# Relational graph layer: typed edge gather, weighted mean, layer norms, feed-forward

A Trainium2 kernel in Tile, and a series of changes to it. Each change is traced through the code, then its result is given.

A first section normalizes `x`, transposes it into `hT`, writes one message table per relation to DRAM, and sums weights for degrees and for the two outer node blocks. A second section gathers message rows per edge tile on GpSimd, scales them on ScalarE and VectorE, and sums them per node block on TensorE, while the outer blocks are summed from whole table chunks. Each block then goes through a layer norm, a transpose into `x1T` (which shares tag `T` with `hT`), and a feed-forward stage through `gT`. `Plan` simulates engines and buffer units, and `emit` issues the operations in planned order; Tile adds the semaphores and the slot waits. A fallback under `tc.If` recomputes the edge sums and the stages after them when an edge lies outside its planned window.

## The inputs

The reference program's inputs, by name, type and shape:

~~~text
x: float32 [625, 512]
src: int32 [20625]
dst: int32 [20625]
edge_type_4: int32 [20625]
edge_weight: float32 [20625]
L0_gnn_W_self: float32 [512, 512]
L0_gnn_b_self: float32 [512]
L0_gnn_W_rel: float32 [4, 512, 512]
L0_gnn_b_rel: float32 [4, 512]
L0_gnn_ln1_g: float32 [512]
L0_gnn_ln1_b: float32 [512]
L0_gnn_ln2_g: float32 [512]
L0_gnn_ln2_b: float32 [512]
L0_gnn_W_ffn1: float32 [512, 1024]
L0_gnn_b_ffn1: float32 [1024]
L0_gnn_W_ffn2: float32 [1024, 512]
L0_gnn_b_ffn2: float32 [512]
~~~

## The kernel

This version passes the check below.

~~~python
from contextlib import ExitStack
import math
import concourse.bass as bass
import concourse.tile as tile
from concourse import mybir
from concourse.masks import make_identity
from concourse._compat import with_exitstack
F32 = mybir.dt.float32
F32R = mybir.dt.float32r
I32 = mybir.dt.int32
BF16 = mybir.dt.bfloat16
AF = mybir.ActivationFunctionType
ALU = mybir.AluOpType
P = 128
class EdgePlan:
    def __init__(self, n_nodes, n_tiles, n_free, nb):
        per_node = 1.0 + n_free / n_nodes
        def edge_of(node, sign):
            q = min(node, n_nodes) / n_nodes
            return node * per_node + sign * (4.0 * math.sqrt(n_free * q * (1.0 - q)) + 1.0)
        self.window = []
        for j in range(n_tiles):
            lo = max((n for n in range(n_nodes) if edge_of(n, 1) <= j * P), default=0)
            hi = min((n for n in range(n_nodes) if edge_of(n, -1) > j * P + P - 1), default=n_nodes)
            self.window.append((lo, hi))
        self.s1, self.s8 = round(P / per_node), round(8 * P / per_node)
        starts = [self.s8 * (j // 8) + self.s1 * (j % 8) for j in range(n_tiles)]
        self.base = min(w[0] - s for w, s in zip(self.window, starts))
        self.width = max(w[1] - s for w, s in zip(self.window, starts)) - self.base
        self.starts = [s + self.base for s in starts]
        self.blocks = [[b for b in range(nb) if lo < (b + 1) * P and hi > b * P] for lo, hi in self.window]
class Plan:
    class Op:
        pass
    def __init__(self, buffers):
        self.buffers, self.ops = dict(buffers), []
    def op(self, engine, us, fn, after=(), take=(), give=(), lag=0.08, rank=None, order=False):
        o = Plan.Op()
        o.engine, o.us, o.fn, o.take, o.give, o.lag, o.rank = engine, us, fn, list(take), list(give), lag, rank
        if engine == "PE":
            o.lag = max(lag, 0.25)
        o.after = [(a, a.us if order and a.engine == engine else a.us + (0.0 if a.engine == engine == "PE" else a.lag))
                   for a in after if a is not None]
        o.n, o.at, o.nexts = len(self.ops), None, []
        for a, _ in o.after:
            a.nexts.append(o)
        self.ops.append(o)
        return o
    def emit(self):
        for o in reversed(self.ops):
            o.tail = o.us + o.lag + max((b.tail for b in o.nexts), default=0.0)
        order = self.times()
        for o in order:
            if o.fn:
                o.fn()
    def times(self):
        left, order, t = list(self.ops), [], 0.0
        free, buffers, back = {"POOL": 3.8}, dict(self.buffers), []
        key = lambda o: (o.rank if o.rank else (4, -o.tail), o.n)
        while left:
            for e in [e for e in back if e[0] <= t + 1e-6]:
                back.remove(e)
                buffers[e[1]] += 1
            can = {}
            for o in left:
                if free.get(o.engine, 0.0) > t + 1e-6 or any(buffers[k] < o.take.count(k) for k in o.take):
                    continue
                if any(a.at is None or a.at + d > t + 1e-6 for a, d in o.after):
                    continue
                if o.engine not in can or key(o) < key(can[o.engine]):
                    can[o.engine] = o
            for o in can.values():
                if any(buffers[k] < o.take.count(k) for k in o.take):
                    continue
                o.at = t
                for k in o.take:
                    buffers[k] -= 1
                back += [(t + o.us + o.lag, k) for k in o.give]
                free[o.engine] = t + o.us
                left.remove(o)
                order.append(o)
            if not can:
                times = [e[0] for e in back] + list(free.values())
                times += [max(a.at + d for a, d in o.after) for o in left
                          if o.after and all(a.at is not None for a, _ in o.after)]
                t = min(x for x in times if x > t + 1e-6)
        return order
@with_exitstack
def gnn_layer(ctx, tc, x, edges, w_self, w_rel, w_ffn1, w_ffn2, rows_in, bf1_in, out, n_edges):
    nc = tc.nc
    N, D = out.shape
    R = w_rel.shape[0]
    F = w_ffn1.shape[1]
    NT = edges.shape[2]
    NB = -(-N // P)
    NP = NB * P
    KD = D // P
    KF = F // P
    EPS = 1e-5
    ep = EdgePlan(N, NT, n_edges - N, NB)
    plan = ep.blocks
    NC = R * NB
    HOTS = 4
    OUTER = (0, NB - 1)
    tiles_of = {b: [j for j in range(NT) if plan[j] == [b]] for b in OUTER}
    outer = [(b, tiles_of[b][0], len(tiles_of[b])) for b in OUTER]
    def window(b, j):
        return max(ep.window[j][0], b * P), min(ep.window[j][1], (b + 1) * P)
    PE, DVE, ACT = mybir.EngineType.PE, mybir.EngineType.DVE, mybir.EngineType.Activation
    const = ctx.enter_context(tc.tile_pool(name="const", bufs=1))
    work = ctx.enter_context(tc.tile_pool(name="work", bufs=2))
    dram = ctx.enter_context(tc.tile_pool(name="dram", bufs=1, space=bass.MemoryType.DRAM))
    ps = ctx.enter_context(tc.tile_pool(name="ps", bufs=4, space=bass.MemoryType.PSUM))
    ps_acc = ctx.enter_context(tc.tile_pool(name="ps_acc", bufs=3, space=bass.MemoryType.PSUM))
    ps_one = ctx.enter_context(tc.tile_pool(name="ps_one", bufs=1, space=bass.MemoryType.PSUM))
    early_stack = ctx.enter_context(ExitStack())
    early = early_stack.enter_context(tc.tile_pool(name="early", bufs=1))
    xs = const.tile([P, NB, D], F32, name="xs")
    brel_bc = early.tile([P, R * D], F32, name="brel_bc")
    rows = const.tile([P, 6 * D], F32, name="rows")
    ed = const.tile([P, 4, NT], I32, name="ed")
    ws_sb = const.tile([P, KD, D], F32, name="ws_sb")
    bf1 = const.tile([P, KF], F32, name="bf1")
    w1_sb = const.tile([P, KD, F], F32, name="w1_sb")
    w2_sb = const.tile([P, KF, D], F32, name="w2_sb")
    def load_x(b0, b1):
        nc.sync.dma_start(xs[:, b0:b1, :], x[b0 * P:b1 * P, :].rearrange("(b p) d -> p b d", p=P))
    def load_wr(r, ks=((0, KD),)):
        wr_sb.setdefault(r, None)
        if wr_sb[r] is None:
            wr_sb[r] = early.tile([P, KD, D], F32, tag="wr", name=f"wr_{r}", bufs=2)
        for k0, k1 in ks:
            nc.sync.dma_start(wr_sb[r][:, k0:k1, :],
                              w_rel[r, k0 * P:k1 * P, :].rearrange("(k p) n -> p k n", p=P))
    wr_sb = {}
    def load_rows(to, n0, n1):
        nc.sync.dma_start(to, bass.AP(tensor=rows_in.tensor, offset=rows_in.offset + n0,
                                      ap=[[0, P], [1, n1 - n0]]))
    load_x(0, 1)
    load_wr(0, [(0, 1)])
    load_x(1, 2)
    load_wr(0, [(1, 2)])
    load_x(2, 3)
    load_wr(0, [(2, 4)])
    load_rows(brel_bc[:, :D], 0, D)
    load_x(3, NB)
    nc.sync.dma_start(ed, edges)
    load_rows(brel_bc[:, D:], D, R * D)
    load_wr(1)
    load_rows(rows, R * D, (R + 6) * D)
    def later_loads(r):
        if r == 0:
            load_wr(2)
            nc.sync.dma_start(ws_sb, w_self.rearrange("(k p) n -> p k n", p=P))
            nc.sync.dma_start(bf1, bf1_in)
        if r == 1:
            load_wr(3)
            nc.sync.dma_start(w1_sb, w_ffn1.rearrange("(k p) f -> p k f", p=P))
        if r == 2:
            nc.sync.dma_start(w2_sb, w_ffn2.rearrange("(k p) n -> p k n", p=P))
    bself_bc, g1_bc, b1_bc, g2_bc, b2_bc, bf2_bc = (
        rows[:, i * D:(i + 1) * D] for i in range(6))
    zeros = const.tile([P, D], BF16, name="zeros")
    nc.vector.memset(zeros, 0.0)
    ident = const.tile([P, P], F32, name="ident")
    make_identity(nc, ident)
    ones = const.tile([P, 1], F32, name="ones")
    nc.vector.memset(ones, 1.0)
    gelu_of = const.tile([P, 1], F32, name="gelu_of")
    half = const.tile([P, 1], F32, name="half")
    nc.vector.memset(half, -0.5)
    rs_col = const.tile([P, 1], F32, name="rs_col")
    nc.vector.memset(rs_col, -8192.0)
    node_row = const.tile([P, NP], F32, name="node_row")
    nc.gpsimd.iota(node_row, pattern=[[1, NP]], base=0, channel_multiplier=0,
                   allow_small_or_imprecise_dtypes=True)
    def variance(in_, name):
        st = work.tile([P, 6], F32, tag="bn", name=f"st_{name}", bufs=HOTS)
        nc.vector.bn_stats(st, in_)
        return aggregate(st, name)
    def aggregate(st, name):
        mv = work.tile([P, 2], F32, tag="mv", name=f"mv_{name}", bufs=HOTS)
        nc.vector.bn_aggr(mv, st)
        t = work.tile([P, 3], F32, tag="rs", name=f"rs_{name}", bufs=HOTS)
        nc.vector.tensor_scalar(t[:, 0:1], mv[:, 1:2], EPS, None, op0=ALU.add)
        return mv[:, 0:1], t
    RS = -8192.0
    def rsqrt_pow(t, scale):
        v, y = t[:, 0:1], t[:, 1:2]
        nc.gpsimd.tensor_tensor(y, v, half, op=ALU.pow)
        if scale:
            nc.gpsimd.tensor_tensor(y, y, rs_col, op=ALU.mult)
        return y
    def turn(in_, name, n=KD):
        p = ps.tile([P, KD, P], F32, tag="ps", name=f"tp_{name}")
        for k in range(n):
            nc.tensor.transpose(p[:, k, :], in_[:, k * P:(k + 1) * P], ident)
        return p
    def transposed(dest, in_, i, name):
        n = dest.shape[1]
        nc.scalar.copy(dest[:, :, i * P:(i + 1) * P], turn(in_, name, n)[:, :n, :])
    z = const.tile([P, NB, D], F32, name="z")
    hT = const.tile([P, KD, NP], F32, tag="T", name="hT")
    def pre_norm(i, mean, t):
        rstd = rsqrt_pow(t, False)
        nb_ = work.tile([P, 1], F32, tag="nb", name=f"nb_{i}", bufs=4)
        nc.vector.tensor_scalar(nb_, mean, rstd, -1.0, op0=ALU.mult, op1=ALU.mult)
        for c in (slice(0, D // 2), slice(D // 2, D)) if i == 0 else (slice(0, D),):
            nc.scalar.activation(z[:, i, c], xs[:, i, c], AF.Relu, bias=nb_, scale=rstd)
    table = dram.tile([R * NP, D], F32, name="table")
    KEPT = 5
    kept = {}
    def table_rows(r, i, between=None):
        p = ps.tile([P, D], F32, tag="ps", name=f"pt_{r}_{i}")
        for k in range(KD):
            if k == KD // 2 and between:
                between()
            nc.tensor.matmul(p, hT[:, k, i * P:(i + 1) * P], wr_sb[r][:, k, :],
                             start=(k == 0), stop=(k == KD - 1))
        c = r * NB + i
        if c >= NC - KEPT:
            m = kept[c] = const.tile([P, D], F32, name=f"m_{c}")
        else:
            m = early.tile([P, D], F32, tag="msg", name=f"m_{c}", bufs=3)
        nc.vector.tensor_add(m, p, brel_bc[:, r * D:(r + 1) * D])
        row0 = r * NP + i * P
        nc.sync.dma_start(table[row0:row0 + P, :], m)
    def self_part(i):
        p = []
        def half_of(k0):
            if k0 == 0:
                p.append(ps.tile([P, D], F32, tag="ps", name=f"pz_{i}"))
            for k in range(k0, k0 + KD // 2):
                nc.tensor.matmul(p[0], hT[:, k, i * P:(i + 1) * P], ws_sb[:, k, :],
                                 start=(k == 0), stop=(k == KD - 1))
        def done():
            nc.vector.tensor_add(z[:, i, :], p[0], z[:, i, :])
            nc.sync.dma_start(z_kept[i * P:(i + 1) * P, :], z[:, i, :])
        return (lambda: half_of(0)), (lambda: half_of(KD // 2)), done
    z_kept = dram.tile([NP, D], F32, name="z_kept")
    fl = const.tile([P, 3, NT], F32, name="fl")
    src_f, dst_f, typ_f = fl[:, 0, :], fl[:, 1, :], fl[:, 2, :]
    wgt = ed[:, 3, :].bitcast(F32)
    row_i = const.tile([P, NT], I32, name="row_i")
    n_out = const.tile([1, 1], I32, name="n_out")
    lim = early.tile([P, 4, NT], F32, name="lim")
    limits = []
    for j in range(NT):
        b0, b1 = plan[j][0], plan[j][-1]
        limits.append(window(b0, j) if b0 == b1 and b0 in OUTER else (b0 * P, (b1 + 1) * P))
    def set_limits(a):
        j0 = 0
        for j in range(1, NT + 1):
            if j == NT or limits[j][a] != limits[j0][a]:
                nc.gpsimd.memset(lim[:, a, j0:j], float(limits[j0][a]))
                j0 = j
    def edge_columns():
        nc.vector.scalar_tensor_tensor(row_i, typ_f, float(NP), src_f, op0=ALU.mult, op1=ALU.add)
    def count_outside():
        nc.vector.tensor_tensor(lim[:, 0, :], dst_f, lim[:, 0, :], op=ALU.is_lt)
        nc.vector.tensor_tensor(lim[:, 1, :], dst_f, lim[:, 1, :], op=ALU.is_ge)
        nc.vector.tensor_scalar(lim[:, 3, :], lim[:, 2, :], float(ep.width), None, op0=ALU.is_ge)
        nc.vector.tensor_scalar(lim[:, 2, :], lim[:, 2, :], 0.0, None, op0=ALU.is_lt)
        cnt = const.tile([P, 1], F32, name="cnt")
        nc.vector.reduce_sum(cnt, lim.rearrange("p a t -> p (a t)"), axis=mybir.AxisListType.X)
        def total():
            pcnt = ps.tile([P, D], F32, tag="ps", name="pcnt")
            nc.tensor.matmul(pcnt[0:1, 0:1], cnt, ones, start=True, stop=True)
            nc.vector.tensor_copy(n_out, pcnt[0:1, 0:1])
        return total
    NE = sum(n for _, _, n in outer)
    GW = D // NC
    outer_tiles = [(b, j) for b, j0, n in outer for j in range(j0, j0 + n)]
    bank_of = []
    for b, j in outer_tiles:
        lo, hi = window(b, j)
        if not bank_of or bank_of[-1][0] != b or hi - bank_of[-1][1] > GW:
            bank_of.append([b, lo, hi])
        else:
            bank_of.append(bank_of[-1])
            bank_of[-1][2] = hi
    key = early.tile([P, 3, NE], F32, name="key")
    sums_w = {}
    key_row = early.tile([P, GW * NC], F32, name="key_row")
    nc.gpsimd.iota(key_row, pattern=[[1, GW * NC]], base=0, channel_multiplier=0,
                   allow_small_or_imprecise_dtypes=True)
    w2 = early.tile([P, 2, NE], F32R, name="w2")
    def outer_columns():
        ki = key[:, 0:2, :].bitcast(I32)
        nc.vector.tensor_copy(fl, ed[:, 0:3, :])
        k = 0
        for b, j0, n in outer:
            to, at = slice(k, k + n), slice(j0, j0 + n)
            nc.vector.tensor_scalar(ki[:, 0, to], ed[:, 0, at], P - 1, None, op0=ALU.bitwise_and)
            nc.vector.tensor_scalar(ki[:, 1, to], ed[:, 0, at], 7, None, op0=ALU.logical_shift_right)
            nc.vector.tensor_scalar(key[:, 2, to], lim[:, 0, at], float(b * P), None, op0=ALU.max)
            nc.vector.tensor_sub(key[:, 2, to], dst_f[:, at], key[:, 2, to])
            nc.vector.tensor_copy(w2[:, 0, to], wgt[:, at])
            nc.vector.tensor_sub(w2[:, 1, to], wgt[:, at], w2[:, 0, to].bitcast(F32))
            k += n
        nc.vector.tensor_copy(key[:, 0:2, :], ki)
        k = 0
        for _, j0, n in outer:
            to, at = slice(k, k + n), slice(j0, j0 + n)
            nc.vector.scalar_tensor_tensor(key[:, 1, to], typ_f[:, at], float(NB), key[:, 1, to],
                                           op0=ALU.mult, op1=ALU.add)
            k += n
        nc.vector.scalar_tensor_tensor(key[:, 1, :], key[:, 2, :], float(NC), key[:, 1, :],
                                       op0=ALU.mult, op1=ALU.add)
    bank = []
    def empty_bank(k):
        b, n0, n1 = bank_of[k]
        p, t = bank[-1], early.tile([P, D], F32, tag="sum", name=f"sum_{b}_{n0}", bufs=3)
        if b not in sums_w:
            sums_w[b] = const.tile([P, NC, P], F32, name=f"sums_w{b}")
            for a, e in ((0, n0 - b * P), (max(bk[2] for bk in bank_of if bk[0] == b) - b * P, P)):
                for a_ in range(a, e, GW):
                    n = min(GW, e - a_)
                    nc.scalar.activation(sums_w[b][:, :, a_:a_ + n], key_row[:, :NC * n].rearrange(
                        "p (c n) -> p c n", c=NC), AF.Copy, scale=0.0)
            both = n0
        else:
            m0, both, t_ = sums[-1]
            nc.vector.tensor_add(t[:, :(both - n0) * NC], p[:, :(both - n0) * NC],
                                 t_[:, (n0 - m0) * NC:(both - m0) * NC])
        sums.append((n0, n1, t))
        if n1 > both:
            nc.scalar.copy(t[:, (both - n0) * NC:(n1 - n0) * NC], p[:, (both - n0) * NC:(n1 - n0) * NC])
        end = bank_of[k + 1][1] if k + 1 < NE and bank_of[k + 1][0] == b else n1
        nc.scalar.copy(sums_w[b][:, :, n0 - b * P:end - b * P].rearrange("p c n -> p n c"),
                       t[:, :(end - n0) * NC].rearrange("p (n c) -> p n c", c=NC))
    sums = []
    def first_of_bank(k):
        return k == 0 or bank_of[k - 1] is not bank_of[k]
    def outer_hots(k0, n):
        oh = early.tile([P, 2, P], F32, tag="os", name=f"os_{k0}", bufs=2)
        ohw = early.tile([P, 2, 2, P], F32R, tag="ohw", name=f"ohw_{k0}", bufs=OH)
        nc.vector.tensor_tensor(oh[:, :n, :], key[:, 0, k0:k0 + n].unsqueeze(2).to_broadcast([P, n, P]),
                                node_row[:, :P].unsqueeze(1).to_broadcast([P, n, P]), op=ALU.is_equal)
        ows = []
        for k in range(k0, k0 + n):
            b, j = outer_tiles[k]
            lo, hi = window(b, j)
            if first_of_bank(k):
                hi = bank_of[k][2]
            for part in range(2):
                nc.scalar.activation(ohw[:, k - k0, part, :], oh[:, k - k0, :], AF.Copy,
                                     scale=w2[:, part, k:k + 1].bitcast(F32))
            ow = early.tile([P, GW * NC], F32R, tag="od", name=f"od_{k}", bufs=OD)
            nc.vector.tensor_scalar(ow[:, :(hi - lo) * NC], key_row[:, :(hi - lo) * NC], key[:, 1, k:k + 1],
                                    None, op0=ALU.is_equal)
            ows.append(ow)
        return k0, n, ohw, ows
    def outer_sums(k0, n, ohw, ows):
        for k, ow in zip(range(k0, k0 + n), ows):
            _, n0, n1 = bank_of[k]
            lo, hi = window(*outer_tiles[k])
            last = k + 1 == NE or first_of_bank(k + 1)
            if first_of_bank(k):
                bank.append(ps_acc.tile([P, D], F32, tag="acc", name=f"bank_{k}"))
            for part in range(2):
                start = part == 0 and first_of_bank(k)
                end = n1 if start else hi
                nc.tensor.matmul(bank[-1][:, (lo - n0) * NC:(end - n0) * NC], ohw[:, k - k0, part, :],
                                 ow[:, :(end - lo) * NC], start=start, stop=(last and part == 1))
            if last:
                empty_bank(k)
    rdeg = const.tile([P, NB], F32, name="rdeg")
    W = ep.width
    starts = early.tile([P, -(-NT // 8), 8], F32, name="starts")
    nc.gpsimd.iota(starts, pattern=[[ep.s8, -(-NT // 8)], [ep.s1, 8]], base=ep.base, channel_multiplier=0,
                   allow_small_or_imprecise_dtypes=True)
    dst_mod = const.tile([P, NT], F32, name="dst_mod")
    mod_i = early.tile([P, NT], I32, name="mod_i")
    def degree_columns():
        nc.vector.tensor_sub(lim[:, 2, :], dst_f, starts.rearrange("p a b -> p (a b)")[:, :NT])
        rel = early.tile([P, NT], BF16, name="rel")
        nc.vector.tensor_copy(rel, lim[:, 2, :])
        row_w = const.tile([P, W], BF16, name="row_w")
        nc.vector.tensor_copy(row_w, node_row[:, :W])
        w3 = const.tile([P, NT, 3], BF16, name="w3")
        rest = early.tile([P, NT], F32, name="rest")
        nc.vector.tensor_copy(w3[:, :, 0], wgt)
        nc.vector.tensor_sub(rest, wgt, w3[:, :, 0])
        nc.vector.tensor_copy(w3[:, :, 1], rest)
        nc.vector.tensor_sub(w3[:, :, 2], rest, w3[:, :, 1])
        nc.vector.tensor_scalar(mod_i, ed[:, 1, :], P - 1, None, op0=ALU.bitwise_and)
        nc.vector.tensor_copy(dst_mod, mod_i)
        return rel, row_w, w3
    def degree_hots(j0, nj, rel, row_w, w3):
        oc = work.tile([P, nj, W], BF16, tag="oc", name=f"oc_{j0}", bufs=HOTS)
        nc.vector.tensor_tensor(oc, rel[:, j0:j0 + nj].unsqueeze(2).to_broadcast([P, nj, W]),
                                row_w.unsqueeze(1).to_broadcast([P, nj, W]), op=ALU.is_equal)
        return j0, nj, oc, w3
    pdeg = {}
    def degree_sums(j0, nj, oc, w3):
        for j in range(j0, j0 + nj):
            s = ep.starts[j]
            lo, hi = max(s, 0), min(s + W, NP)
            for q in range(lo // D, (hi - 1) // D + 1):
                a, z_ = max(lo, q * D), min(hi, (q + 1) * D)
                if q not in pdeg:
                    pool, tag = (ps_one, "one") if q == 0 else (ps, "ps")
                    pdeg[q] = pool.tile([P, D], F32, tag=tag, name=f"pdeg_{q}")
                    nc.tensor.matmul(pdeg[q][:3, :], zeros[:, :3], zeros, start=True, stop=False)
                last = j == NT - 1 or ep.starts[j + 1] >= (q + 1) * D
                nc.tensor.matmul(pdeg[q][:3, a - q * D:z_ - q * D], w3[:, j, :], oc[:, j - j0, a - s:z_ - s],
                                 start=False, stop=last)
    dg = const.tile([3, NP], F32, name="dg")
    def degree_end():
        for q, p in pdeg.items():
            n = min(D, NP - q * D)
            nc.vector.tensor_copy(dg[:, q * D:q * D + n], p[:3, :n])
        def spread_rows():
            pr = ps.tile([P, D], F32, tag="ps", name="pr")
            for b in range(NB):
                nc.tensor.matmul(pr[:, b:b + 1], dg[:, b * P:(b + 1) * P], ones[:3, :], start=True, stop=True)
            nc.vector.tensor_scalar(rdeg, pr[:, :NB], 1.0, None, op0=ALU.max)
            nc.vector.reciprocal(rdeg, rdeg)
        return spread_rows
    def rsqrt_steps(box, first):
        def col(j):
            return box["t"][:, j:j + 1]
        def guess():
            v, y = col(0), col(1)
            nc.vector.tensor_scalar(y.bitcast(I32), v.bitcast(I32), 1, None, op0=ALU.logical_shift_right)
            nc.vector.tensor_scalar(y.bitcast(I32), y.bitcast(I32), -1.0, float(0x5F3759DF),
                                    op0=ALU.mult, op1=ALU.add)
        def improve(three):
            v, y, a = col(0), col(1), col(2)
            nc.vector.scalar_tensor_tensor(a, y, v, y, op0=ALU.mult, op1=ALU.mult)
            nc.vector.scalar_tensor_tensor(y, a, three, y, op0=ALU.subtract, op1=ALU.mult)
        return [("r0", "DVE", 0.36, guess, [first])] + [
            (f"r{i + 1}", "DVE", 0.40, lambda three=three: improve(three), [f"r{i}"])
            for i, three in enumerate((3.0, 12.0, 768.0))]
    def first_norm(zi, name, got, pool_pow=False):
        def stats_():
            got["st"] = work.tile([P, 6], F32, tag="bn", name=f"st_z{name}", bufs=HOTS)
            nc.vector.bn_stats(got["st"], zi)
        def mean_():
            got["mean"], got["t"] = aggregate(got["st"], f"z{name}")
        def centred():
            got["a"] = edge.tile([P, D], F32, tag="ow", name=f"za_{name}", bufs=OW)
            nc.vector.scalar_tensor_tensor(got["a"], zi, got["mean"], g1_bc, op0=ALU.subtract, op1=ALU.mult)
        def scaled():
            got["x1"] = edge.tile([P, D], F32, tag="ow", name=f"x1_{name}", bufs=OW)
            nc.vector.scalar_tensor_tensor(got["x1"], got["a"], got["t"][:, 1:2], b1_bc, op0=ALU.mult, op1=ALU.add)
        def bias():
            nc.vector.tensor_add(zi, got["x1"], bf2_bc)
        rs = [("r3", "POOL", 1.2, lambda: rsqrt_pow(got["t"], True), ["mean"])] if pool_pow else \
            rsqrt_steps(got, "mean")
        return [("st", "DVE", 0.68, stats_, []), ("mean", "DVE", 0.36, mean_, ["st"])] + rs + [
            ("a", "DVE", 0.70, centred, ["mean"]), ("x1", "DVE", 0.72, scaled, ["a", "r3"]),
            ("bias", "DVE", 0.66, bias, ["x1"])]
    def feed_forward(x1T_b, box, members, name, halves=False):
        H = 5 * D // 8
        nn = members[-1][0].stop
        pus = {}
        def up(f):
            pu = pus[f] = ps.tile([P, D], F32, tag="ps", name=f"pu_{name}_{f}")
            for k in range(KD):
                nc.tensor.matmul(pu[:, :nn], w1_sb[:, k, f * P:(f + 1) * P], x1T_b[:, k, :nn],
                                 start=(k == 0), stop=(k == KD - 1))
        def act(f):
            nc.scalar.activation(box["gT"][:, f, :nn], pus[f][:, :nn], AF.Gelu, bias=bf1[:, f:f + 1])
        def down(i):
            at, zi, xi, store = members[i]
            n = at.stop - at.start
            cols = [slice(0, H), slice(H, D)] if halves else [slice(0, D)]
            po, got = {}, {}
            def part(h, f0, f1):
                c = cols[h]
                w = c.stop - c.start
                if f0 == 0:
                    po[h] = ps.tile([P, D], F32, tag="ps", name=f"po_{name}_{i}_{h}")
                for f in range(f0, f1):
                    nc.tensor.matmul(po[h][:n, :w], box["gT"][:, f, at], w2_sb[:, f, c],
                                     start=(f == 0), stop=(f == KF - 1))
            def summed(h):
                c = cols[h]
                if h == 0:
                    got["y"] = edge.tile([P, D], F32, tag="ow", name=f"y_{name}_{i}", bufs=OW)
                    got["st"] = work.tile([P, 2, 6], F32, tag="bn", name=f"st_y{name}_{i}", bufs=HOTS)
                    if n < P:
                        nc.vector.tensor_copy(got["y"], zi)
                nc.vector.tensor_add(got["y"][:n, c], po[h][:n, :c.stop - c.start], zi[:n, c])
            def stats_(h):
                nc.vector.bn_stats(got["st"][:, h, :], got["y"][:, cols[h]])
            def mean_():
                got["mean"], got["t"] = aggregate(got["st"][:, :len(cols), :], f"y{name}_{i}")
            def centred():
                got["a"] = edge.tile([P, D], F32, tag="ow", name=f"ya_{name}_{i}", bufs=OW)
                nc.vector.scalar_tensor_tensor(got["a"], got["y"], got["mean"], g2_bc,
                                               op0=ALU.subtract, op1=ALU.mult)
            def scaled():
                for c in cols:
                    nc.vector.scalar_tensor_tensor(got["y"][:, c], got["a"][:, c], got["t"][:, 1:2], xi[:, c],
                                                   op0=ALU.mult, op1=ALU.add)
                    store(got["y"], c)
            n_f = 2 * len(cols)
            parts = [(h, f, f + n_f, n_f * 0.87 * (cols[h].stop - cols[h].start) / D, lambda h=h, f=f: part(h, f, f + n_f))
                     for h in range(len(cols)) for f in range(0, KF, n_f)]
            norm = []
            for h in range(len(cols)):
                w = (cols[h].stop - cols[h].start) / D
                norm.append((f"y{h}", "DVE", 0.66 * w + (0.5 if n < P else 0.0), lambda h=h: summed(h),
                             [f"po{h}", "z"] + ([f"y{h - 1}"] if h else [])))
                norm.append((f"st{h}", "DVE", 0.70 * w, lambda h=h: stats_(h), [f"y{h}"]))
            norm.append(("mean", "DVE", 0.36, mean_, [f"st{h}" for h in range(len(cols))]))
            norm += rsqrt_steps(got, "mean")
            norm.append(("a", "DVE", 0.70, centred, ["mean"]))
            norm.append(("scaled", "DVE", 0.72, scaled, ["a", "r3"]))
            norm.append(("stored", "SP", 0.0, None, ["scaled"]))
            return parts, norm
        return [(lambda f=f: up(f), lambda f=f: act(f)) for f in range(KF)], [down(i) for i in range(len(members))]
    def store_block(b, o, c):
        n = min(P, N - b * P)
        whole = n if n == P else n // 16 * 16
        nc.sync.dma_start(out[b * P:b * P + whole, c], o[:whole, c])
        if whole < n:
            nc.scalar.dma_start(out[b * P + whole:N, c], o[whole:n, c])
    DG = 27
    MS = 7
    OD = 7
    OH = 4
    WARM = 13
    HL = 6
    LO = 5
    OHS = 4
    OW = 6
    GT = 1
    GATHER = 1.33
    LA = 3
    chunks = [(j0, min(DG, NT - j0)) for j0 in range(0, NT, DG)]
    groups, k = [], 0
    for _, _, n in outer:
        groups += [(k + a, min(2, n - a)) for a in range(0, n, 2)]
        k += n
    with tc.manual_schedule(engines={PE, DVE, ACT, mybir.EngineType.Pool}):
        stats = variance(xs[:, 0, :], "x0")
        def next_norm(i):
            nonlocal stats
            if i < NB:
                pre_norm(i, *stats)
            if i + 1 < NB:
                stats = variance(xs[:, i + 1, :], f"x{i + 1}")
        warm = ps_one.tile([P, D], F32, tag="one", name="warm")
        for _ in range(WARM):
            nc.tensor.matmul(warm, zeros[:, :P], zeros, start=True, stop=True)
        next_norm(0)
        hots, hots_1, made = [], [], 0
        for k in (0, 2):
            transposed(hT[:, k:k + 2], z[:, 0, k * P:(k + 2) * P], 0, f"h0_{k}")
        next_norm(1)
        set_limits(0)
        for r in range(R):
            for i in range(NB):
                def next_transposed():
                    transposed(hT, z[:, i + 1, :], i + 1, f"h{i + 1}")
                    next_norm(i + 2)
                table_rows(r, i, next_transposed if r == 0 and i + 1 < NB else None)
                while hots_1:
                    outer_sums(*hots_1.pop(0))
                if (r, i) == (0, 2):
                    outer_columns()
                for _ in range(2):
                    if (r, i) >= (0, 2) and groups:
                        hots_1.append(outer_hots(*groups.pop(0)))
                if (r, i) == (0, NB - 1):
                    set_limits(1)
                if (r, i) == (1, 0):
                    nc.scalar.activation(gelu_of, ones, AF.Gelu)
                if (r, i) == (2, 0):
                    edge_columns()
                    cols = degree_columns()
                if r == 3:
                    nc.vector.tensor_add(z[:, i, :], z[:, i, :], bself_bc)
                    nc.vector.tensor_add(xs[:, i, :], xs[:, i, :], b2_bc)
                if (r, i) == (3, 0):
                    for g_bc in (g1_bc, g2_bc):
                        nc.vector.tensor_scalar(g_bc, g_bc, 1.0 / RS, None, op0=ALU.mult)
                if hots and (r, i) > (2, 2):
                    degree_sums(*hots.pop(0))
                if r >= 2 and i > 0 and made < len(chunks):
                    hots.append(degree_hots(*chunks[made], *cols))
                    made += 1
                if (r, i) == (2, NB - 1):
                    total_outside = count_outside()
            later_loads(r)
        for made_ in hots_1:
            outer_sums(*made_)
        for made_ in hots:
            degree_sums(*made_)
        spread_rows = degree_end()
    early_stack.close()
    edge = ctx.enter_context(tc.tile_pool(name="edge", bufs=3))
    x1T = const.tile([P, KD, NP], F32, tag="T", name="x1T")
    of_sum = {}
    for j in range(NT):
        if len(plan[j]) > 1 or plan[j][0] not in OUTER:
            of_sum.setdefault(tuple(plan[j]), []).append(j)
    order_of = sorted(of_sum, key=lambda bs: (not set(bs) & set(OUTER), -bs[0] if set(bs) & set(OUTER) else bs))
    inner = [b for b in range(NB) if b not in OUTER]
    together = [[OUTER[1]], [OUTER[0]]] + [[b] for b in inner]
    place = {b: i for i, b in enumerate(b for bs in together for b in bs)}
    G = 4
    todo = Plan(dict(ms=MS, hi=HL, lo=LO, oh=OHS, tr=LA, ps=4, acc=3, one=1, ow=2 * OW, gT=2 * GT))
    op = todo.op
    at_ = {}
    turned_down = op("PE", 0.3, lambda: at_.update(spread=spread_rows()), rank=(2, 0.5), take=["ps"])
    spread = op("DVE", 0.5, None, after=[turned_down], give=["ps"], rank=(0.6,))
    def read_outside():
        at_["outside"] = nc.values_load(n_out[0:1, 0:1], min_val=0, max_val=2 * P * NT)
    own = {}
    for n, b in enumerate((OUTER[1], inner[-1], OUTER[0], inner[0], inner[1])):
        first, second, done = self_part(b)
        rank = (2, (0, 1, 3, 5, 6)[n])
        s = op("PE", 1.74, first, take=["ps"], rank=rank)
        s = op("PE", 1.74, second, after=[s], lag=0.25, rank=rank)
        own[b] = op("DVE", 0.68, done, after=[s], give=["ps"], rank=(0.6,))
    acc = {}
    adds = {b: [] for b in range(NB)}
    def gather(j, ms):
        ms[j] = edge.tile([P, D], F32, tag="ms", name=f"ms_{j}", bufs=MS)
        nc.gpsimd.indirect_dma_start(
            out=ms[j], out_offset=None, in_=table[:, :],
            in_offset=bass.IndirectOffsetOnAxis(ap=row_i[:, j:j + 1], axis=0))
    def high(j, ms, hi):
        hi[j] = edge.tile([P, D], F32R, tag="hi", name=f"hi_{j}", bufs=HL)
        nc.scalar.activation(hi[j], ms[j], AF.Copy, scale=wgt[:, j:j + 1])
    def low(j, ms, hi, lo):
        lo[j] = edge.tile([P, D], F32R, tag="lo", name=f"lo_{j}", bufs=LO)
        nc.vector.scalar_tensor_tensor(lo[j], ms[j], wgt[:, j:j + 1], hi[j].bitcast(F32),
                                       op0=ALU.mult, op1=ALU.subtract)
    def edge_hots(bs, j, ng, ohs):
        ohs[0] = edge.tile([P, G, P], F32R, tag="oh", name=f"oh_{j}", bufs=OHS)
        d, row = (dst_f, node_row[:, bs[0] * P:(bs[0] + 1) * P]) if len(bs) == 1 else (dst_mod, node_row[:, :P])
        nc.vector.tensor_tensor(
            ohs[0][:, :ng, :], d[:, j:j + ng].unsqueeze(2).to_broadcast([P, ng, P]),
            row.unsqueeze(1).to_broadcast([P, ng, P]), op=ALU.is_equal)
    def edge_sum(bs, j, k, ohs, hi, lo):
        tiles = of_sum[bs]
        if j == tiles[0]:
            acc[bs] = ps_acc.tile([P, D], F32, tag="acc", name=f"acc{bs[0]}_{len(bs)}")
        nc.tensor.matmul(acc[bs], ohs[0][:, k, :], hi[j], start=(j == tiles[0]), stop=False)
        nc.tensor.matmul(acc[bs], ohs[0][:, k, :], lo[j], start=False, stop=(j == tiles[-1]))
    def add_to(b, of, rows_):
        nc.vector.scalar_tensor_tensor(z[rows_, b, :], of()[rows_, :], rdeg[rows_, b:b + 1], z[rows_, b, :],
                                       op0=ALU.mult, op1=ALU.add)
    H = P // 2
    ms, hi, lo = {}, {}, {}
    g_last, n = None, 0
    for bs in order_of:
        tiles = of_sum[bs]
        m = None
        for k, j in enumerate(tiles):
            rank = (0, n)
            if k % G == 0:
                ng, ohs = min(G, len(tiles) - k), [None]
                hots_op = op("DVE", 0.17 * ng + 0.03, lambda bs=bs, j=j, ng=ng, ohs=ohs: edge_hots(bs, j, ng, ohs),
                             take=["oh"], rank=(0.5, n))
            g_last = op("POOL", GATHER, lambda j=j: gather(j, ms), after=[g_last], take=["ms"], lag=2.4, order=True,
                        rank=rank)
            h = op("ACT", 0.69, lambda j=j: high(j, ms, hi), after=[g_last], take=["hi"], rank=rank)
            l = op("DVE", 0.70, lambda j=j: low(j, ms, hi, lo), after=[h], take=["lo"], give=["ms"], rank=rank)
            end = j == tiles[-1]
            m = op("PE", 0.47, lambda bs=bs, j=j, k=k, ohs=ohs: edge_sum(bs, j, k % G, ohs, hi, lo),
                   after=[h, l, hots_op, m], take=["acc"] if k == 0 else [],
                   give=["hi", "lo"] + (["oh"] if end or k % G == G - 1 else []), lag=0.25, rank=rank)
            n += 1
        for q, b in enumerate(bs):
            half_ = slice(0, P) if len(bs) == 1 else slice(H, P) if q == 0 else slice(0, H)
            m = op("DVE", 0.72, lambda b=b, bs=bs, half_=half_: add_to(b, lambda: acc[bs], half_),
                   after=[m, spread, own[b]], give=["acc"] if b == bs[-1] else [], rank=(1, n))
            adds[b].append(m)
    def chunk_load(c, q):
        kept[c] = edge.tile([P, D], F32, tag="tr", name=f"tr_{c}_{q}", bufs=LA)
        nc.sync.dma_start(kept[c], table[c * P:(c + 1) * P, :])
    def chunk_sum(b, c, i):
        if i == 0:
            acc[b,] = ps_one.tile([P, D], F32, tag="one", name=f"acc{b}")
        nc.tensor.matmul(acc[b,], sums_w[b][:, c, :], kept[c], start=(i == 0), stop=(i == NC - 1))
    first_pass = list(range(NC - KEPT, NC)) + list(range(NC - KEPT))
    second_pass = first_pass[:-LA - 1:-1] + first_pass[:-LA]
    m = ld = None
    c_ready = {}
    for q, b in enumerate((OUTER[1], OUTER[0])):
        chunks_ = second_pass if q else first_pass
        for i, c in enumerate(chunks_):
            stays = c >= NC - KEPT
            again = i < LA if q else i >= NC - LA
            if not stays and not (q and again):
                ld = op("SP", 0.3, lambda c=c, q=q: chunk_load(c, q), after=[ld], take=["tr"], lag=3.0, order=True,
                        rank=(0, i))
                c_ready[c] = ld
            m = op("PE", 0.87, lambda b=b, c=c, i=i: chunk_sum(b, c, i), after=[m, c_ready.get(c)],
                   take=["one"] if i == 0 else [], give=[] if stays or (again and not q) else ["tr"], lag=0.25,
                   rank=(2, 2 + 2 * q + 0.01 * i))
            if (q, i) == (0, 8):
                t = op("PE", 0.1, lambda: total_outside(), after=[m], take=["ps"], give=["ps"], lag=2.0, rank=(2, 2.085))
            if (q, i) == (0, 16):
                op("PE", 0.1, read_outside, after=[t, m], rank=(2, 2.165))
        adds[b].append(op("DVE", 0.72, lambda b=b: add_to(b, lambda: acc[b,], slice(0, P)),
                          after=[m, spread, own[b]], give=["one"], rank=(1, n)))
    turned = {}
    sums_done = {}
    for b in range(NB):
        got, dep = {}, adds[b]
        steps = first_norm(z[:, b, :], b, got, pool_pow=(b == inner[-1]))
        made = {}
        for name, eng, us, fn, needs in steps:
            made[name] = op(eng, us, fn, after=[made[a] for a in needs] if needs else dep,
                            take=["ow"] * (2 if name in ("a", "x1") else 0),
                            give=["ow"] * {"x1": 2, "bias": 1}.get(name, 0), rank=None)
        p = [None]
        t = op("PE", 0.46, lambda got=got, p=p, b=b: p.__setitem__(0, turn(got["x1"], f"x1_{b}")),
               after=[made["x1"]], take=["ps"], give=["ow"], rank=(3,))
        turned[b] = op("ACT", 0.62, lambda p=p, b=b: nc.scalar.copy(x1T[:, :, place[b] * P:(place[b] + 1) * P], p[0]),
                       after=[t], give=["ps"], rank=None)
        sums_done[b] = made["bias"]
    d_last = None
    for blocks in together:
        members, n = [], 0
        last = blocks == together[-1]
        for b in blocks:
            nb_ = min(P, N - b * P)
            members.append((slice(n, n + nb_), z[:, b, :], xs[:, b, :], lambda o, c, b=b: store_block(b, o, c)))
            n += nb_
        at = place[blocks[0]] * P
        box = {}
        def new_gT(box=box, name=blocks[0]):
            box["gT"] = edge.tile([P, KF, 2 * P], F32, tag="gT", name=f"gT_{name}", bufs=GT)
        ups, downs = feed_forward(x1T[:, :, at:at + len(blocks) * P], box, members, blocks[0], halves=last)
        gel = []
        for f, (up, act) in enumerate(ups):
            d_last = op("PE", 1.66 if len(blocks) > 1 else 0.91,
                        (lambda up=up, new_gT=new_gT: (new_gT(), up())) if f == 0 else up,
                        after=[turned[b] for b in blocks] + [d_last], take=["ps"] + (["gT"] * 2 if f == 0 else []),
                        rank=None)
            gel.append(op("ACT", 0.46 if len(blocks) > 1 else 0.37, act, after=[d_last], give=["ps"], rank=None))
        for i, (parts, norm) in enumerate(downs):
            made, d = {}, None
            for h, f0, f1, us, fn in parts:
                d = op("PE", us, fn, after=gel[f0:f1] + [d], take=["ps"] if f0 == 0 else [],
                       give=["gT"] * (2 // len(downs)) if f1 == KF and h == parts[-1][0] else [], rank=None)
                made[f"po{h}"] = d
            made["z"] = sums_done[blocks[i]]
            for name, eng, us, fn, needs in norm:
                made[name] = op(eng, us, fn, after=[made[a] for a in needs],
                                take=["ow"] * (2 if name in ("y0", "a") else 0),
                                give=["ps"] if name[0] == "y" else ["ow"] * 4 if name == "stored" else [], rank=None)
    with tc.manual_schedule(engines={PE, DVE, ACT, mybir.EngineType.Pool, mybir.EngineType.SP}):
        todo.emit()
    with tc.If(at_["outside"] > 0):
        NG = N // NB
        dg = const.tile([P, NB], F32, name="dg_all")
        nc.vector.memset(dg, 0.0)
        nc.vector.memset(z, 0.0)
        with tc.For_i(0, NT, 1) as j:
            gi = const.tile([P, 1], I32, name="gi")
            nc.vector.tensor_copy(gi, row_i[:, bass.ds(j, 1)])
            gw = const.tile([P, 2], F32, name="gw")
            nc.vector.tensor_copy(gw[:, 0:1], dst_f[:, bass.ds(j, 1)])
            nc.vector.tensor_copy(gw[:, 1:2], wgt[:, bass.ds(j, 1)])
            gm = edge.tile([P, D], F32, tag="ow", name="gm", bufs=OW)
            nc.gpsimd.indirect_dma_start(
                out=gm, out_offset=None, in_=table[:, :],
                in_offset=bass.IndirectOffsetOnAxis(ap=gi[:, 0:1], axis=0))
            go = const.tile([P, NP], F32, tag="T", name="go")
            nc.vector.tensor_scalar(go, node_row, gw[:, 0:1], gw[:, 1:2],
                                    op0=ALU.is_equal, op1=ALU.mult)
            pd = ps.tile([P, D], F32, tag="ps", name="pd")
            for b in range(NB):
                pg = ps_one.tile([P, D], F32, tag="one", name=f"pg{b}")
                nc.tensor.matmul(pg[:NG], go[:, b * NG:(b + 1) * NG], gm, start=True, stop=True)
                nc.vector.tensor_add(z[:NG, b, :], z[:NG, b, :], pg[:NG])
                nc.tensor.matmul(pd[:NG, b:b + 1], go[:, b * NG:(b + 1) * NG], ones, start=True, stop=True)
            nc.vector.tensor_add(dg[:NG], dg[:NG], pd[:NG, :NB])
        nc.vector.tensor_scalar(dg, dg, 1.0, None, op0=ALU.max)
        nc.vector.reciprocal(dg, dg)
        with tc.For_i(0, NB, 1) as b:
            zb = edge.tile([P, D], F32, tag="ms", name="zb", bufs=MS)
            nc.sync.dma_start(zb, z_kept[bass.ds(b * NG, P), :])
            xb = edge.tile([P, D], F32, tag="ms", name="xb", bufs=MS)
            nc.sync.dma_start(xb, x[bass.ds(b * NG, P), :])
            nc.vector.tensor_add(xb, xb, b2_bc)
            rd = work.tile([P, 1], F32, tag="rd", name="rd")
            nc.vector.tensor_copy(rd, dg[:, bass.ds(b, 1)])
            ext = edge.tile([P, D], F32, tag="ms", name="ext", bufs=MS)
            nc.vector.tensor_copy(ext, z[:, bass.ds(b, 1), :].rearrange("p b d -> p (b d)"))
            nc.vector.scalar_tensor_tensor(zb, ext, rd, zb, op0=ALU.mult, op1=ALU.add)
            got = {}
            for _, _, _, step, _ in first_norm(zb, "again", got):
                step()
            x1T = const.tile([P, KD, NP], F32, tag="T", name="x1T_again")
            transposed(x1T, got["x1"], 0, "x1_again")
            box = {"gT": edge.tile([P, KF, 2 * P], F32, tag="gT", name="gT_again", bufs=GT)}
            ups, downs = feed_forward(
                x1T[:, :, :P], box,
                [(slice(0, P), zb, xb, lambda o, c: nc.sync.dma_start(out[bass.ds(b * NG, NG), :], o[:NG]))], "again")
            for up, act in ups:
                up()
                act()
            for parts, norm in downs:
                for *_, step in parts:
                    step()
                for _, _, _, step, _ in norm:
                    if step:
                        step()
_WS = ["L0_gnn_W_self", "L0_gnn_W_rel", "L0_gnn_W_ffn1", "L0_gnn_W_ffn2"]
_ROWS = ["L0_gnn_b_rel", "L0_gnn_b_self", "L0_gnn_ln1_g", "L0_gnn_ln1_b", "L0_gnn_ln2_g",
         "L0_gnn_ln2_b", "L0_gnn_b_ffn2"]
_OUTS = [((625, 512), "float32")]
def kernel(**inputs):
    import numpy as _np
    import concourse.bacc as _bacc
    from concourse.bass_utils import run_bass_kernel_spmd as _run
    nc = _bacc.Bacc("TRN2", target_bir_lowering=False, num_devices=1)
    a = {k: _np.ascontiguousarray(v) for k, v in inputs.items()}
    n_nodes = a["x"].shape[0]
    n_edges = a["src"].shape[0]
    nt = -(-n_edges // P)
    def tiled(v, fill):
        v = _np.concatenate([v, _np.full(nt * P - n_edges, fill, v.dtype)])
        return v.reshape(nt, P).T
    edges = _np.ascontiguousarray(_np.stack([
        tiled(a["src"], 0), tiled(a["dst"], n_nodes - 1), tiled(a["edge_type_4"], 0),
        tiled(a["edge_weight"], 0).view(_np.int32)], axis=1))
    x = _np.concatenate([a["x"], _np.zeros((-n_nodes % P, a["x"].shape[1]), a["x"].dtype)])
    rows = _np.concatenate([a[k].reshape(-1) for k in _ROWS])[None]
    bf1 = _np.ascontiguousarray(a["L0_gnn_b_ffn1"].reshape(-1, P).T)
    arrays, args = {}, []
    for name, v in [("x", x), ("edges", edges), *((k, a[k]) for k in _WS), ("rows", rows), ("bf1", bf1)]:
        arrays[f"in_{name}_dram"] = v
        args.append(nc.dram_tensor(f"in_{name}_dram", v.shape, mybir.dt.from_np(v.dtype), kind="ExternalInput").ap())
    for i, (shape, dtype) in enumerate(_OUTS):
        dt = mybir.dt.from_np(_np.dtype(dtype))
        args.append(nc.dram_tensor(f"out_{i}_dram", shape, dt, kind="ExternalOutput").ap())
    with tile.TileContext(nc) as tc:
        gnn_layer(tc, *args, n_edges)
    r = _run(nc, [arrays], core_ids=[0])
    return r.results[0]["out_0_dram"]
~~~

## The check

Each version is built for the chip and then run in the instruction-level simulator with its race detector on. The run must end, and the outputs must be finite and agree with the reference within bounds. A version can fail by a data race (a PSUM bank conflict among them), a semaphore race, a deadlock, NaN or inf, wrong values, a read of memory that it has not written, or a refusal by the build. The simulator fills memory that was never written with NaN and refuses most reads of bytes that still belong to an earlier tile. Tile gives a tile its slot at its first write; tiles of one tag take their slots in the order in which the code first writes them, while other ready work may be reordered; a deadlock over slots is found when the kernel is built.

## Change 1, to the kernel above

~~~diff
--- before.py
+++ after.py
@@ -55,7 +55,7 @@
                 o.fn()
     def times(self):
         left, order, t = list(self.ops), [], 0.0
-        free, buffers, back = {"POOL": 3.8}, dict(self.buffers), []
+        free, buffers, back = {"POOL": 4.2}, dict(self.buffers), []
         key = lambda o: (o.rank if o.rank else (4, -o.tail), o.n)
         while left:
             for e in [e for e in back if e[0] <= t + 1e-6]:
@@ -233,10 +233,11 @@
             for k in range(k0, k0 + KD // 2):
                 nc.tensor.matmul(p[0], hT[:, k, i * P:(i + 1) * P], ws_sb[:, k, :],
                                  start=(k == 0), stop=(k == KD - 1))
-        def done():
+        def added():
             nc.vector.tensor_add(z[:, i, :], p[0], z[:, i, :])
+        def keep():
             nc.sync.dma_start(z_kept[i * P:(i + 1) * P, :], z[:, i, :])
-        return (lambda: half_of(0)), (lambda: half_of(KD // 2)), done
+        return (lambda: half_of(0)), (lambda: half_of(KD // 2)), added, keep
     z_kept = dram.tile([NP, D], F32, name="z_kept")
     fl = const.tile([P, 3, NT], F32, name="fl")
     src_f, dst_f, typ_f = fl[:, 0, :], fl[:, 1, :], fl[:, 2, :]
@@ -526,11 +527,12 @@
     WARM = 13
     HL = 6
     LO = 5
-    OHS = 4
+    OHS = 5
     OW = 6
-    GT = 1
-    GATHER = 1.33
-    LA = 3
+    GT = 2
+    GATHER = 1.35
+    KEEP = 6.0
+    LA = 5
     chunks = [(j0, min(DG, NT - j0)) for j0 in range(0, NT, DG)]
     groups, k = [], 0
     for _, _, n in outer:
@@ -613,11 +615,12 @@
         at_["outside"] = nc.values_load(n_out[0:1, 0:1], min_val=0, max_val=2 * P * NT)
     own = {}
     for n, b in enumerate((OUTER[1], inner[-1], OUTER[0], inner[0], inner[1])):
-        first, second, done = self_part(b)
+        first, second, added, kept_ = self_part(b)
         rank = (2, (0, 1, 3, 5, 6)[n])
-        s = op("PE", 1.74, first, take=["ps"], rank=rank)
-        s = op("PE", 1.74, second, after=[s], lag=0.25, rank=rank)
-        own[b] = op("DVE", 0.68, done, after=[s], give=["ps"], rank=(0.6,))
+        s = op("PE", 1.735, first, take=["ps"], rank=rank)
+        s = op("PE", 1.735, second, after=[s], lag=0.25, rank=rank)
+        s = op("DVE", 0.68, added, after=[s], give=["ps"], rank=(0.6,))
+        own[b] = op("SP", 0.1, kept_, after=[s], lag=KEEP, rank=(0, 0))
     acc = {}
     adds = {b: [] for b in range(NB)}
     def gather(j, ms):
@@ -659,7 +662,7 @@
                 ng, ohs = min(G, len(tiles) - k), [None]
                 hots_op = op("DVE", 0.17 * ng + 0.03, lambda bs=bs, j=j, ng=ng, ohs=ohs: edge_hots(bs, j, ng, ohs),
                              take=["oh"], rank=(0.5, n))
-            g_last = op("POOL", GATHER, lambda j=j: gather(j, ms), after=[g_last], take=["ms"], lag=2.4, order=True,
+            g_last = op("POOL", GATHER, lambda j=j: gather(j, ms), after=[g_last], take=["ms"], lag=2.6, order=True,
                         rank=rank)
             h = op("ACT", 0.69, lambda j=j: high(j, ms, hi), after=[g_last], take=["hi"], rank=rank)
             l = op("DVE", 0.70, lambda j=j: low(j, ms, hi, lo), after=[h], take=["lo"], give=["ms"], rank=rank)
@@ -690,7 +693,7 @@
             stays = c >= NC - KEPT
             again = i < LA if q else i >= NC - LA
             if not stays and not (q and again):
-                ld = op("SP", 0.3, lambda c=c, q=q: chunk_load(c, q), after=[ld], take=["tr"], lag=3.0, order=True,
+                ld = op("SP", 0.3, lambda c=c, q=q: chunk_load(c, q), after=[ld], take=["tr"], lag=4.5, order=True,
                         rank=(0, i))
                 c_ready[c] = ld
             m = op("PE", 0.87, lambda b=b, c=c, i=i: chunk_sum(b, c, i), after=[m, c_ready.get(c)],
@@ -729,11 +732,11 @@
         at = place[blocks[0]] * P
         box = {}
         def new_gT(box=box, name=blocks[0]):
-            box["gT"] = edge.tile([P, KF, 2 * P], F32, tag="gT", name=f"gT_{name}", bufs=GT)
+            box["gT"] = edge.tile([P, KF, P], F32, tag="gT", name=f"gT_{name}", bufs=GT)
         ups, downs = feed_forward(x1T[:, :, at:at + len(blocks) * P], box, members, blocks[0], halves=last)
         gel = []
         for f, (up, act) in enumerate(ups):
-            d_last = op("PE", 1.66 if len(blocks) > 1 else 0.91,
+            d_last = op("PE", 1.66 if len(blocks) > 1 else 0.89,
                         (lambda up=up, new_gT=new_gT: (new_gT(), up())) if f == 0 else up,
                         after=[turned[b] for b in blocks] + [d_last], take=["ps"] + (["gT"] * 2 if f == 0 else []),
                         rank=None)
@@ -794,7 +797,7 @@
                 step()
             x1T = const.tile([P, KD, NP], F32, tag="T", name="x1T_again")
             transposed(x1T, got["x1"], 0, "x1_again")
-            box = {"gT": edge.tile([P, KF, 2 * P], F32, tag="gT", name="gT_again", bufs=GT)}
+            box = {"gT": edge.tile([P, KF, P], F32, tag="gT", name="gT_again", bufs=GT)}
             ups, downs = feed_forward(
                 x1T[:, :, :P], box,
                 [(slice(0, P), zb, xb, lambda o, c: nc.sync.dma_start(out[bass.ds(b * NG, NG), :], o[:NG]))], "again")
~~~

The change splits `done` into `added` and an SP-issued `keep`, halves `gT` tiles to width `P`, sets `OHS`, `GT` and `LA` to 5, 2 and 5, and retunes planned times. Two things are to be checked: whether `keep` reads each `z` block before `add_to` rewrites it, and whether the reordered `tr` loads and `second_pass` use only chunks still held in `LA` slots.

`added` is a DVE op that writes `z[:, i, :]`; `keep` is an SP op with `after=[s]`, and `own[b]` is now that SP op. Every `add_to` of block `b` lists `own[b]` in `after`, and `times` admits it only 0.1 + `KEEP` = 6.1 after `keep` was placed. Emission is therefore add, `dma_start`, `add_to`, and Tile's tracked write-after-read makes the DVE wait until the DMA has read `z`.

With `NC` = 20, `KEPT` = 5 and `LA` = 5, the first pass loads chunks 0 to 14 and gives no unit for 10 to 14. `second_pass` begins 14, 13, 12, 11, 10: it reads those five held tiles, gives their units, uses the resident 15 to 19, then reloads 0 to 9. The reload of chunk 0 is the sixteenth take from five units, so eleven gives come before it: ten of the first pass and the one of chunk 14's second read. `kept[0]` is rebound only after its first sum, and 25 takes meet 25 gives. Each group in `together` holds one block, so `nn` is at most `P`, and the 4 `gT` units, taken in twos, match the two slots.

Verdict: it passes the check.

Result: the version passed the check.

## Change 2, to the kernel above

~~~diff
--- before.py
+++ after.py
@@ -601,7 +601,7 @@
             of_sum.setdefault(tuple(plan[j]), []).append(j)
     order_of = sorted(of_sum, key=lambda bs: (not set(bs) & set(OUTER), -bs[0] if set(bs) & set(OUTER) else bs))
     inner = [b for b in range(NB) if b not in OUTER]
-    together = [[OUTER[1]], [OUTER[0]]] + [[b] for b in inner]
+    together = [OUTER] + [[b] for b in inner]
     place = {b: i for i, b in enumerate(b for bs in together for b in bs)}
     G = 4
     todo = Plan(dict(ms=MS, hi=HL, lo=LO, oh=OHS, tr=LA, ps=4, acc=3, one=1, ow=2 * OW, gT=2 * GT))
@@ -612,9 +612,9 @@
     def read_outside():
         at_["outside"] = nc.values_load(n_out[0:1, 0:1], min_val=0, max_val=2 * P * NT)
     own = {}
-    for n, b in enumerate((OUTER[1], inner[-1], OUTER[0], inner[0], inner[1])):
+    for n, b in enumerate((OUTER[1], inner[-1], inner[0], OUTER[0], inner[1])):
         first, second, done = self_part(b)
-        rank = (2, (0, 1, 3, 5, 6)[n])
+        rank = (2, n if n < 4 else 4.5)
         s = op("PE", 1.74, first, take=["ps"], rank=rank)
         s = op("PE", 1.74, second, after=[s], lag=0.25, rank=rank)
         own[b] = op("DVE", 0.68, done, after=[s], give=["ps"], rank=(0.6,))
@@ -673,35 +673,30 @@
             m = op("DVE", 0.72, lambda b=b, bs=bs, half_=half_: add_to(b, lambda: acc[bs], half_),
                    after=[m, spread, own[b]], give=["acc"] if b == bs[-1] else [], rank=(1, n))
             adds[b].append(m)
-    def chunk_load(c, q):
-        kept[c] = edge.tile([P, D], F32, tag="tr", name=f"tr_{c}_{q}", bufs=LA)
-        nc.sync.dma_start(kept[c], table[c * P:(c + 1) * P, :])
-    def chunk_sum(b, c, i):
-        if i == 0:
-            acc[b,] = ps_one.tile([P, D], F32, tag="one", name=f"acc{b}")
-        nc.tensor.matmul(acc[b,], sums_w[b][:, c, :], kept[c], start=(i == 0), stop=(i == NC - 1))
-    first_pass = list(range(NC - KEPT, NC)) + list(range(NC - KEPT))
-    second_pass = first_pass[:-LA - 1:-1] + first_pass[:-LA]
+    chunk_at = list(range(NC - KEPT, NC)) + list(range(NC - KEPT))
+    def chunk_load(i):
+        kept[chunk_at[i]] = edge.tile([P, D], F32, tag="tr", name=f"tr_{i}", bufs=LA)
+        nc.sync.dma_start(kept[chunk_at[i]], table[chunk_at[i] * P:(chunk_at[i] + 1) * P, :])
+    def chunk_sum(i):
+        for b in OUTER:
+            if i == 0:
+                pool, tag = (ps_acc, "acc") if b == OUTER[0] else (ps_one, "one")
+                acc[b,] = pool.tile([P, D], F32, tag=tag, name=f"acc{b}")
+            nc.tensor.matmul(acc[b,], sums_w[b][:, chunk_at[i], :], kept[chunk_at[i]],
+                             start=(i == 0), stop=(i == NC - 1))
     m = ld = None
-    c_ready = {}
-    for q, b in enumerate((OUTER[1], OUTER[0])):
-        chunks_ = second_pass if q else first_pass
-        for i, c in enumerate(chunks_):
-            stays = c >= NC - KEPT
-            again = i < LA if q else i >= NC - LA
-            if not stays and not (q and again):
-                ld = op("SP", 0.3, lambda c=c, q=q: chunk_load(c, q), after=[ld], take=["tr"], lag=3.0, order=True,
-                        rank=(0, i))
-                c_ready[c] = ld
-            m = op("PE", 0.87, lambda b=b, c=c, i=i: chunk_sum(b, c, i), after=[m, c_ready.get(c)],
-                   take=["one"] if i == 0 else [], give=[] if stays or (again and not q) else ["tr"], lag=0.25,
-                   rank=(2, 2 + 2 * q + 0.01 * i))
-            if (q, i) == (0, 8):
-                t = op("PE", 0.1, lambda: total_outside(), after=[m], take=["ps"], give=["ps"], lag=2.0, rank=(2, 2.085))
-            if (q, i) == (0, 16):
-                op("PE", 0.1, read_outside, after=[t, m], rank=(2, 2.165))
+    for i in range(NC):
+        if i >= KEPT:
+            ld = op("SP", 0.3, lambda i=i: chunk_load(i), after=[ld], take=["tr"], lag=3.0, order=True, rank=(0, i))
+        m = op("PE", 1.74, lambda i=i: chunk_sum(i), after=[m, ld], take=["acc", "one"] if i == 0 else [],
+               give=["tr"] if i >= KEPT else [], lag=0.25, rank=(2, 4 + 0.01 * i if i < 3 else 5 + 0.01 * i))
+        if i == 6:
+            c = op("PE", 0.1, lambda: total_outside(), after=[m], take=["ps"], give=["ps"], lag=2.0, rank=(2, 5.065))
+        if i == 10:
+            op("PE", 0.1, read_outside, after=[c, m], rank=(2, 5.105))
+    for b in OUTER:
         adds[b].append(op("DVE", 0.72, lambda b=b: add_to(b, lambda: acc[b,], slice(0, P)),
-                          after=[m, spread, own[b]], give=["one"], rank=(1, n)))
+                          after=[m, spread, own[b]], give=["acc" if b == OUTER[0] else "one"], rank=(1, n)))
     turned = {}
     sums_done = {}
     for b in range(NB):
~~~

The change pairs the outer blocks in one feed-forward group, sums each table chunk into both accumulators in one pass, and reorders `self_part`. Two things are to be checked: whether every `hT` read by `self_part` is emitted before the first write of `x1T`, and whether the `acc`, `one`, `tr` and `gT` slots are released in the order in which the plan takes them.

The halves of `self_part` are PE ops of ranks (2, 0) to (2, 4.5); `turn` has rank (3,), and each copy into `x1T` follows its `turn`. `first` has no `after` and takes one `ps`, as `turn` does, so whenever a `turn` is ready an unplaced `first` is ready with the smaller key. `second` is ready once PE is free, because the PE-to-PE lag is 0. All ten halves, the last readers of `hT`, are emitted before any write of `x1T`.

The op at `i == 0` takes one of three `acc` units and the single `one`; the two `add_to` ops give one of each after the twentieth `chunk_sum`. Fifteen loads take `tr`, and sums 5 to 19 give it after both matmuls read the tile. The pair's first `up` takes both `gT` units and its two `downs` give 1 each, so the next group starts after the last read. Its 128 + 113 = 241 columns fit `2 * P`. Every take is emitted after the gives it uses, so no slot wait points forward.

Verdict: it passes the check.

Result: the version passed the check.

## Change 3, to the kernel above

~~~diff
--- before.py
+++ after.py
@@ -729,7 +729,7 @@
         at = place[blocks[0]] * P
         box = {}
         def new_gT(box=box, name=blocks[0]):
-            box["gT"] = edge.tile([P, KF, 2 * P], F32, tag="gT", name=f"gT_{name}", bufs=GT)
+            box["gT"] = edge.tile([P, KF, P], F32, tag="gT", name=f"gT_{name}", bufs=GT)
         ups, downs = feed_forward(x1T[:, :, at:at + len(blocks) * P], box, members, blocks[0], halves=last)
         gel = []
         for f, (up, act) in enumerate(ups):
~~~

The change narrows the `gT` tile made by `new_gT` from `2 * P` columns to `P`, leaving `gT_again` at `2 * P`. Two things are to be checked: whether every group in `together` keeps `nn` and its `at` slices within `P` columns, and whether tiles of two shapes can share the tag `gT` and its slot.

`together` is `[[OUTER[1]], [OUTER[0]]] + [[b] for b in inner]`, so each group holds one block. `members` gets `slice(0, nb_)` with `nb_ = min(P, N - b * P)`: 128 for blocks 0 to 3 and 625 - 512 = 113 for block 4. `nn` is that stop, `act` writes `box["gT"][:, f, :nn]`, and `part` reads `box["gT"][:, f, at]` over the same columns. For the last group `halves` splits the columns of `w2_sb`, not those of `gT`. No access passes column 128, and every column read has been written.

`new_gT` and `gT_again` name the same pool and tag and both pass `bufs=GT` = 1. Tiles of one tag share slots sized to the largest of them, so the slot keeps the size of `gT_again`, `KF * 2 * P` words, and pool `edge` keeps its size. Each first `up` takes both `gT` units, and the single `down` gives 2 at its last part, so one planned tile is live at a time. The fallback is traced after `todo.emit()`, behind the last planned read.

Verdict: it passes the check.

Result: the version passed the check.

## Change 4, on top of change 2

~~~diff
--- before.py
+++ after.py
@@ -612,9 +612,9 @@
     def read_outside():
         at_["outside"] = nc.values_load(n_out[0:1, 0:1], min_val=0, max_val=2 * P * NT)
     own = {}
-    for n, b in enumerate((OUTER[1], inner[-1], inner[0], OUTER[0], inner[1])):
+    for n, b in enumerate((OUTER[1], inner[-1], OUTER[0], inner[0], inner[1])):
         first, second, done = self_part(b)
-        rank = (2, n if n < 4 else 4.5)
+        rank = (2, (0, 1, 3, 5, 6)[n])
         s = op("PE", 1.74, first, take=["ps"], rank=rank)
         s = op("PE", 1.74, second, after=[s], lag=0.25, rank=rank)
         own[b] = op("DVE", 0.68, done, after=[s], give=["ps"], rank=(0.6,))
~~~

The change swaps `OUTER[0]` and `inner[0]` in the `self_part` order and gives the five blocks ranks 0, 1, 3, 5 and 6. Two things are to be checked: whether every `self_part` read of `hT` is emitted before the first copy into `x1T`, which shares tag `T`, and whether `own[b]` precedes each `add_to` without a circular wait over `acc` or `ps`.

The five blocks now have ranks (2, 0), (2, 1), (2, 3), (2, 5) and (2, 6), all below the (3,) of `turn`. `first` has no `after` and needs one `ps`; `turn` needs one too. At any tick where `turn` could be placed, an unplaced `first` is also ready and wins the key, and `second` is ready as soon as PE is free. Rank (2, 6) lies behind the chunk sums at (2, 5.19) but still ahead of every `turn`. All reads of `hT` are emitted before the first copy into `x1T`, so the one `T` slot is released by earlier code.

Each `add_to` has `own[b]` in `after`, so it is emitted after `done`. An accumulator may hold an `acc` unit while it waits for `own[b]`, but no half of `self_part` takes `acc`. While a `first` is unplaced, `ps` is held only by earlier `self_part` tiles, by `turned_down` and by `total_outside`; `own`, `spread` or the op itself gives it back without needing `acc`. The wait runs one way, and no circle forms.

Verdict: it passes the check.

Result: the version passed the check.

## Change 5, on top of change 2

~~~diff
--- before.py
+++ after.py
@@ -730,7 +730,7 @@
         for f, (up, act) in enumerate(ups):
             d_last = op("PE", 1.66 if len(blocks) > 1 else 0.91,
                         (lambda up=up, new_gT=new_gT: (new_gT(), up())) if f == 0 else up,
-                        after=[turned[b] for b in blocks] + [d_last], take=["ps"] + (["gT"] * 2 if f == 0 else []),
+                        after=[turned[b] for b in blocks] + [d_last], take=["ps"] + (["gT"] if f == 0 else []),
                         rank=None)
             gel.append(op("ACT", 0.46 if len(blocks) > 1 else 0.37, act, after=[d_last], give=["ps"], rank=None))
         for i, (parts, norm) in enumerate(downs):
~~~

The change makes each feed-forward group's first `up` take one `gT` unit rather than two, leaving the gives and the initial `gT=2 * GT` alone. Two things are to be checked: whether the plan's `gT` count still limits live tiles to the `GT` slots, and whether each group's last `down` read of `gT` is emitted before the next group's first `act` write.

The plan starts with `gT=2 * GT` = 2 units for one slot. The pair's first `up` now takes 1 and leaves 1, which is all that the first `up` of group `[1]` asks for. Nothing makes that group wait for the pair's two `downs`, so two tiles can be live on one slot.

Feed-forward ops have `rank=None` and sort by `-o.tail`. `d_last` chains all later `up` ops, so those of group `[1]` have longer tails than the pair's `down` parts. Block 1's edge sums outrank the chunk pass, and its `turn` at (3,) outranks feed-forward, so these `up` ops become ready and go first. On ACT, group `[1]`'s first `act` needs the `gT` slot, which the pair's tile keeps until its last `down` read. On PE, those reads stand behind more `up` ops. The four `ps` slots fill with `pu` tiles and a `turn` tile, all emptied by the blocked `act` itself or by ACT ops queued behind it. The next `up` waits for `ps`, the `downs` wait behind it, and the `act` waits for the `downs`. `high` is stuck on ACT too, so the seven `ms` slots fill and gathers stop.

Verdict: it deadlocks.

Result: the version deadlocked.

~~~text
DeadlockException: Deadlock detected!
Tile gT_1_2557 (needed by I-2585, InstActivation from kernel.py::465) is waiting for a slot of tag 'gT' of pool 'edge' (bufs=1); all of that tag's slots are held by gT_0_2315.
Tile ms_126_2665 (needed by I-2668, InstDMACopy from kernel.py::625) is waiting for a slot of tag 'ms' of pool 'edge' (bufs=7); all of that tag's slots are held by ms_119_2544, ms_120_2563, ms_121_2575, ms_122_2596, ms_123_2614, ms_124_2630, ms_125_2649.
Tile pu_1_3_2620 (needed by I-2621, InstMatmult from kernel.py::462) is waiting for a slot of tag 'ps' of pool 'ps' (bufs=4); all of that tag's slots are held by pu_1_0_2558, pu_1_1_2591, pu_1_2_2607, tp_x1_2_2579.
If the tiles on a line above must be live at the same time, raise bufs= for their tag or give some of them another tag.
[cut]
~~~
